# A change to a kernel

A Trainium2 kernel in raw Bass. Each change is traced through the code before it is run; then its result is given, and at the end why.

## The kernel

This version passes the check below. Parts that the changes do not touch are left out, as marked.

~~~python
from contextlib import ExitStack
import concourse.bass as bass
from concourse import mybir
F32 = mybir.dt.float32
F32R = mybir.dt.float32r
BF16 = mybir.dt.bfloat16
I32 = mybir.dt.int32
U8 = mybir.dt.uint8
ALU = mybir.AluOpType
ACT = mybir.ActivationFunctionType
AX_X = mybir.AxisListType.X
P = 128
D = 256
KT = D // P
EPS = 1e-5
BIG = 1e30
NT = 7
CK = NT * P
HK = CK // 2
H0, DH0 = 16, 64
H1, DH1 = 16, 16
HPT = P // DH1
# ... lines 23 to 25 left out
EA = E1 + NS1
GR, TG, TE = 4, 2, 8
NST, DTR = 16, 64
def build(nc, t, out, stop=9):
    with ExitStack() as top:
        def sb(name, shape, dt=F32, ctx=top):
            return ctx.enter_context(nc.sbuf_tensor(name, shape, dt))
        ps = top.enter_context(nc.psum_tensor("ps", [P, 8, 512], F32))
        named = {}
        def sem(name):
            if name not in named:
                named[name] = top.enter_context(nc.semaphore(name))
            return named[name]
        count = {}
        def link(eng, ins, name):
            count[name] = count.get(name, 0) + 1
            ins.then_inc(sem(name), 1)
            eng.wait_ge(sem(name), count[name])
        v = {}
        def keep(name, shape, dt=F32):
            v[name] = sb(name, shape, dt)
            return v[name]
# ... lines 48 to 94 left out
        def norm_scalar(act, n):
            act.wait_ge(sem("var_ready"), n + 1)
            nc.scalar.activation(sd[:, :], vare[:, :], ACT.Sqrt).then_inc(sem("sd_ready"), 1)
        def norm_tensor(pe, n):
            pe.wait_ge(sem("xn_ready"), n + 1)
            for k in range(KT):
                mm = nc.tensor.transpose(ps[:, 7, k * P:(k + 1) * P], xn[:, k * P:(k + 1) * P], ident[:, :])
            mm.then_inc(sem("xn_turned"), 1)
            pe.wait_ge(sem("xnT_ready"), n + 1)
# ... lines 104 to 121 left out
            v["wd"] = sb("wd", [P, EA, D], F32, experts)
# ... lines 123 to 127 left out
def finish(nc, sem, res, out, stages):
    with nc.Block() as block:
        @block.sync
        def _(sp):
            if stages < 6:
                for n, c in (("mix1_in", 32), ("w1_in", 16), ("w2_in", 16), ("b1_in", 16), ("router0_in", 48), ("late_in", 16 * 6), ("wx_in", 32), ("wd_in", 16 * (stages > 4))):
                    if c:
                        sp.wait_ge(sem(n), c)
            sp.wait_ge(sem("res_ready"), stages)
            sp.dma_start(out[:, :], res[:, :]).then_inc(sem("out_stored"), 16)
            sp.wait_ge(sem("out_stored"), 16)
def by_pair(x):
    return x[:, :, :].rearrange("p (m s) q -> p m s q", s=2)
def q_ps(ps):
    return ps[:, 0:2, :].rearrange("p b (m q) -> p (b m) q", q=P)
def stage_context(nc, t, sb, sem, link, ps, norms, v):
# ... lines 144 to 149 left out
    PIECES = H0
    FIRST = 6
    SCALE = DH0 ** -0.5
    W = H0 * DH0
    with ExitStack() as keep:
        U = sb("U", [P, H0, D], F32, keep)
        den = sb("den", [P, H0], F32, keep)
        with ExitStack() as loop:
# ... lines 158 to 160 left out
            qh = sb("qh", [P, H0, P], F32R, loop)
            ql = sb("ql", [P, H0, P], F32R, loop)
            K = sb("K", [P, H0, CK], F32R, loop)
# ... lines 164 to 183 left out
            UT = raw[:, 0:2 * D].rearrange("p (s k q) -> p s k q", s=2, k=KT)
            oT = raw[:, 2 * D:2 * D + H0 // 2 * P].rearrange("p (m q) -> p m q", q=P)
            S = [ps[:, 2 * i:2 * i + 2, 0:HK] for i in range(2)]
            pT_ps = ps[:, 4:6, :].rearrange("p b n -> p (b n)")[:, 0:CK]
            O = ps[:, 6, 0:D]
            halves = (slice(0, DH0), slice(DH0, P))
            def piece_bank(g, first):
                return 4 + g % 4 if first else 7
            def piece_of(g, s):
                return 2 * (g // 2) + s, slice((g % 2) * HK, (g % 2 + 1) * HK)
            with nc.Block() as block:
# ... lines 195 to 212 left out
                    def nought(x):
                        return v["zero"][:, 0:1].unsqueeze(2).broadcast_to([P, x.shape[1], x.shape[2]])
                    def split(raw, hi, lo, ready, n):
                        nc.gpsimd.tensor_tensor(hi[:, :, :], raw[:, :, :], nought(raw), ALU.add).then_inc(sem("split_hi"), 1)
                        pool.wait_ge(sem("split_hi"), n)
                        nc.gpsimd.tensor_tensor(lo[:, :, :], raw[:, :, :], hi[:, :, :].bitcast(F32),
                                                ALU.subtract).then_inc(sem(ready), 1)
# ... lines 220 to 261 left out
                def _(act):
# ... lines 263 to 275 left out
                    def high_parts(g, first=False):
                        for s in range(2):
                            h, cols = piece_of(g, s)
                            nc.scalar.copy(K[halves[s], h, cols], ps[halves[s], piece_bank(g, first), 0:HK]).then_inc(
                                sem("kh_ready"), 1)
                    def exp_step(u):
                        par, h, b = (u // H0) % 2, u % H0, u % 2
                        nc.scalar.activation(al[:, b:b + 1], nm[:, 1 - par, h:h + 1], ACT.Exp,
                                             bias=nm[:, par, h:h + 1], scale=-1.0)
                        nc.scalar.activation(prob[:, :, :], S[b], ACT.Exp, bias=nm[:, par, h:h + 1],
                                             scale=1.0, accum_out=rs[:, b:b + 1]).then_inc(sem("exp_done"), 1)
# ... lines 287 to 313 left out
                    def turned_sums(m):
                        act.wait_ge(sem("U_turned"), m + 1)
                        nc.scalar.copy(raw[:, 0:2 * D], ps[:, 7, :]).then_inc(sem("UT_ready"), 1)
# ... lines 317 to 321 left out
                def _(dve):
# ... lines 323 to 333 left out
                    ins.then_inc(sem("ql_ready"), 1)
                    def low_parts(g, first=False):
                        for s in range(2):
                            h, cols = piece_of(g, s)
                            ins = nc.vector.tensor_tensor(K[halves[1 - s], h, cols], ps[halves[s], piece_bank(g, first), 0:HK],
                                                          K[halves[s], h, cols].bitcast(F32), ALU.subtract)
                        ins.then_inc(sem("kl_ready"), 1)
                    def max_step(u):
                        nc.vector.tensor_reduce(nmx[:, :], S[u % 2], mybir.AxisListType.XY, ALU.max,
                                                negate=True).then_inc(sem("chunk_max"), 1)
                    def new_max(u):
                        par, h = (u // H0) % 2, u % H0
                        nc.vector.tensor_tensor(nm[:, par, h:h + 1], nm[:, 1 - par, h:h + 1], nmx[:, :],
                                                ALU.min).then_inc(sem("max_done"), 1)
# ... lines 348 to 382 left out
                    def scale_sums(m):
                        h = 2 * m
                        dve.wait_ge(sem("pv_free"), 2 + H0 * (chunks - 1) + h + 2)
                        link(dve, nc.vector.reciprocal(rden[:, h:h + 2], den[:, h:h + 2]), "post_chain")
                        nc.vector.tensor_scalar(U[:, h, :], U[:, h, :], rden[:, h:h + 1], None, ALU.mult)
                        nc.vector.tensor_scalar(U[:, h + 1, :], U[:, h + 1, :], rden[:, h + 1:h + 2], None,
                                                ALU.mult).then_inc(sem("U_scaled"), 1)
                    def outputs(m):
                        dve.wait_ge(sem("projected"), m + 1)
                        nc.vector.tensor_copy(oT[halves[0], m, :], ps[halves[0], 7, 0:P])
                        nc.vector.tensor_copy(oT[halves[1], m, :], ps[halves[0], 7, P:2 * P]).then_inc(sem("oT_ready"), 1)
                    with dve.Fori(0, last) as i:
                        round_of(i, False)
# ... lines 396 to 401 left out
                def _(pe):
# ... lines 403 to 410 left out
                    def piece(g, b, first=False):
                        m, n = g // 2, 0
                        for w, c in ((wkh, cTh[b]), (wkl, cTh[b]), (wkh, cTl[b])):
                            if first and g == 0 and n == KT:
                                pe.wait_ge(sem("wk_split"), 2)
                            if first and g == 0 and n == 2 * KT:
                                pe.wait_ge(sem("cT_ready"), 1)
                            for k in range(KT):
                                mm = nc.tensor.matmul(ps[:, piece_bank(g, first), 0:HK], w[:, k, m * P:(m + 1) * P],
                                                      c[:, k, (g % 2) * HK:(g % 2 + 1) * HK],
                                                      start=(n == 0), stop=(n == 3 * KT - 1))
                                n += 1
                        mm.then_inc(sem("piece_done"), 1)
                    def scores(u):
                        h, b = u % H0, u % 2
                        for half in range(2):
                            cols = slice(half * HK, (half + 1) * HK)
                            nc.tensor.matmul(S[b][:, half, :], qh[:, h, :], K[:, h, cols], start=True, stop=False)
                            mm = nc.tensor.matmul(S[b][:, half, :], ql[:, h, :], K[:, h, cols], start=False, stop=True)
                        mm.then_inc(sem("scores_done"), 1)
                    pe.wait_ge(sem("split_hi"), 1)
                    pe.wait_ge(sem("wkh_ready"), 1)
                    for g in range(PIECES):
                        if g >= 4:
                            pe.wait_ge(sem("kl_ready"), g - 3)
                        piece(g, 0, True)
                        if g == FIRST:
                            pe.wait_ge(sem("ql_doubled"), 1)
# ... lines 439 to 441 left out
                    def round_of(i, end):
                        for u in range(steps):
# ... lines 444 to 451 left out
                            if makes:
# ... lines 453 to 455 left out
                                piece(g, (c + 1) % 2)
                            if not (end and u + 2 >= steps):
                                if u % 2 == 0:
                                    pe.wait_ge(sem("kl_ready"), i * steps + ((u + 2) // H0 * PIECES + (u + 2) % H0 + 2))
                                scores(u + 2)
                            if not makes and g % 2 == 1 and g > 1:
                                project(g // 2 - 1)
                            if g == 0:
# ... lines 464 to 474 left out
                            mm.then_inc(sem("pv_done"), 1)
                            if not makes and g % 2 == 0 and g > 0:
                                turn(g // 2 - 1)
                    def turn(m):
                        if m == 0:
                            pe.wait_ge(sem("kl_ready"), PIECES * chunks)
                        else:
                            pe.wait_ge(sem("oT_ready"), m)
                        pe.wait_ge(sem("U_scaled"), m + 1)
                        for s in range(2):
                            for k in range(KT):
                                col = s * D + k * P
                                mm = nc.tensor.transpose(ps[:, 7, col:col + P], U[:, 2 * m + s, k * P:(k + 1) * P],
                                                         ident[:, :])
                        mm.then_inc(sem("U_turned"), 1)
                    def project(m):
                        if m == 0:
                            pe.wait_ge(sem("post_in"), 48)
                        pe.wait_ge(sem("UT_ready"), m + 1)
                        for s in range(2):
                            for k in range(KT):
                                mm = nc.tensor.matmul(ps[0:DH0, 7, s * P:(s + 1) * P],
                                                      wv[:, k, (2 * m + s) * DH0:(2 * m + s + 1) * DH0], UT[:, s, k, :],
                                                      start=(k == 0), stop=(k == KT - 1))
                        mm.then_inc(sem("projected"), 1)
                    with pe.Fori(0, last) as i:
                        round_of(i, False)
                    round_of(last, True)
                    pe.wait_ge(sem("consts_ready"), 1)
                    pe.wait_ge(sem("oT_ready"), H0 // 2 - 1)
                    nc.tensor.matmul(ps[:, 0, 0:D], ones[0:1, :], v["brow"][0:1, 0:D], start=True, stop=False)
                    for m in range(H0 // 2):
                        if m == H0 // 2 - 1:
# ... lines 508 to 513 left out
def stage_mix1(nc, t, sb, sem, link, ps, norms, v):
    norm_vector, norm_scalar, norm_tensor = norms
    res, xnT, ident = v["res"], v["xnT"], v["ident"]
    wg, wu, wd, below = v["wg"], v["wu"], v["wd"], v["below"]
    FACTOR = 2.5
    EB = 4
    blocks = [range(e, min(e + EB, EA)) for e in range(0, EA, EB)]
    with ExitStack() as own:
        sc = sb("f_sc", [P, E1], F32, own)
        ch = sb("f_ch", [P, E1], F32, own)
        best = sb("f_best", [P, GR, 8], F32, own)
        gs = sb("f_gs", [P, GR], F32, own)
        gsel = sb("f_gsel", [P, GR], F32, own)
        grank = sb("f_grank", [P, GR], F32, own)
        gw = sb("f_gw", [P, GR, GR], F32, own)
        gt = sb("f_gt", [P, GR, GR], F32, own)
        top = sb("f_top", [P, TE], F32, own)
        over = sb("f_over", [P, E1], F32, own)
        same = sb("f_same", [P, E1], F32, own)
        PAD = E1 // 2
        run = [sb(f"f_run{i}", [P, PAD + E1], F32, own) for i in range(2)]
        sel = sb("f_sel", [P, E1], F32, own)
        one = sb("f_one", [P, 2], F32, own)
        comb = sb("f_comb", [P, EA], F32, own)
        gate = [sb(f"f_gate{i}", [P, EB * F1], F32, own) for i in range(2)]
        act_ = [sb(f"f_act{i}", [P, EB, P], F32, own) for i in range(2)]
        acc = [res[:, :], sb("f_acc", [P, D], F32, own)[:, :]]
        def y_of(n, j):
            return ps[:, 4 + 2 * (n % 2) + j // 2, (j % 2) * D:(j % 2 + 1) * D]
        with nc.Block() as block:
            @block.vector
            def _(dve):
                for i in range(2):
                    nc.vector.memset(run[i][:, 0:PAD], 0.0)
                norm_vector(dve, 5)
                def gated(n):
                    b, w = n % 2, len(blocks[n]) * P
                    dve.wait_ge(sem("gate_ready"), n + 1)
                    if n >= 2:
                        dve.wait_ge(sem("y5_part"), n - 1)
                    nc.vector.tensor_tensor(act_[b][:, :, :].rearrange("p e q -> p (e q)")[:, 0:w], gate[b][:, 0:w],
                                            ps[:, 2 + b, 0:w], ALU.mult).then_inc(sem("act_ready"), 1)
                dve.wait_ge(sem("logits1_exp"), 1)
                link(dve, nc.vector.tensor_scalar(sc[:, :], sc[:, :], 1.0, None, ALU.add), "mix1_chain")
                link(dve, nc.vector.reciprocal(sc[:, :], sc[:, :]), "mix1_chain")
                link(dve, nc.vector.tensor_tensor(ch[:, :], sc[:, :], v["br1"][:, :], ALU.add), "mix1_chain")
                for k in range(GR):
                    ins = nc.vector.max(best[:, k, :], ch[:, k * 8:(k + 1) * 8])
                link(dve, ins, "mix1_chain")
                link(dve, nc.vector.tensor_tensor(gs[:, :], best[:, :, 0], best[:, :, 1], ALU.add), "mix1_chain")
                rank_select(nc, dve, link, "mix1_chain", gs[:, :], GR, TG, gw[:, :, :], gt[:, :, :], grank[:, :],
                            gsel[:, :], below)
                link(dve, nc.vector.tensor_tensor(ch[:, :].rearrange("p (g e) -> p g e", g=GR),
                                                  ch[:, :].rearrange("p (g e) -> p g e", g=GR),
                                                  gsel[:, :].unsqueeze(2).broadcast_to([P, GR, E1 // GR]), ALU.mult), "mix1_chain")
                gated(0)
                link(dve, nc.vector.max(top[:, :], ch[:, :]), "mix1_chain")
                link(dve, nc.vector.tensor_scalar(run[0][:, PAD:], ch[:, :], top[:, TE - 1:TE], None, ALU.is_equal), "mix1_chain")
                link(dve, nc.vector.tensor_scalar(over[:, :], ch[:, :], top[:, TE - 1:TE], None, ALU.is_gt), "mix1_chain")
                nc.vector.tensor_reduce(one[:, 0:1], over[:, :], AX_X, ALU.add)
                nc.vector.tensor_copy(same[:, :], run[0][:, PAD:])
                a, shift = 0, 1
                while shift < E1:
                    link(dve, nc.vector.tensor_tensor(run[1 - a][:, PAD:], run[a][:, PAD:],
                                                      run[a][:, PAD - shift:PAD + E1 - shift], ALU.add), "mix1_chain")
                    a, shift = 1 - a, 2 * shift
                link(dve, nc.vector.tensor_scalar(sel[:, :], run[a][:, PAD:], one[:, 0:1], float(TE), ALU.add,
                                                  ALU.is_le), "mix1_chain")
                link(dve, nc.vector.tensor_tensor(sel[:, :], sel[:, :], same[:, :], ALU.mult), "mix1_chain")
                link(dve, nc.vector.tensor_tensor(sel[:, :], sel[:, :], over[:, :], ALU.add), "mix1_chain")
                gated(1)
                link(dve, nc.vector.tensor_tensor(sel[:, :], sel[:, :], sc[:, :], ALU.mult), "mix1_chain")
                link(dve, nc.vector.tensor_reduce(one[:, 0:1], sel[:, :], AX_X, ALU.add), "mix1_chain")
                link(dve, nc.vector.tensor_scalar(one[:, 0:1], one[:, 0:1], 1e-20, None, ALU.add), "mix1_chain")
                link(dve, nc.vector.reciprocal(one[:, 1:2], one[:, 0:1]), "mix1_chain")
                nc.vector.memset(comb[:, E1:EA], 1.0)
                nc.vector.tensor_scalar(comb[:, 0:E1], sel[:, :], one[:, 1:2], FACTOR, ALU.mult,
                                        ALU.mult).then_inc(sem("mix1_chain_done"), 1)
                dve.wait_ge(sem("mix1_chain_done"), 1)
                def add(n):
                    dve.wait_ge(sem("y5_part"), n + 1)
                    for j, e in enumerate(blocks[n]):
                        y, w = y_of(n, j), comb[:, e:e + 1]
                        if e == 1:
                            ins = nc.vector.tensor_scalar(acc[1], y, w, None, ALU.mult)
                        else:
                            if e > 1:
                                dve.wait_ge(sem("y5_added"), e - 1)
                            ins = nc.vector.scalar_tensor_tensor(acc[e % 2], y, w, acc[e % 2], ALU.mult, ALU.add)
                        ins.then_inc(sem("y5_added"), 1)
                for n in range(len(blocks)):
                    if n + 2 < len(blocks):
                        gated(n + 2)
                    add(n)
                dve.wait_ge(sem("y5_added"), EA)
                nc.vector.tensor_tensor(res[:, :], res[:, :], acc[1], ALU.add).then_inc(sem("res_ready"), 1)
            @block.scalar
            def _(act):
                norm_scalar(act, 5)
                act.wait_ge(sem("logits1_done"), 1)
                nc.scalar.activation(sc[:, :], ps[:, 6, 0:E1], ACT.Exp, scale=-1.0).then_inc(sem("logits1_exp"), 1)
                def silu(n):
                    b, w = n % 2, len(blocks[n]) * F1
                    act.wait_ge(sem("gu_done"), n + 1)
                    if n >= 2:
                        act.wait_ge(sem("act_ready"), n - 1)
                    nc.scalar.activation(gate[b][:, 0:w], ps[:, b, 0:w], ACT.Silu).then_inc(sem("gate_ready"), 1)
                for n in range(len(blocks)):
                    silu(n)
            @block.tensor
            def _(pe):
                norm_tensor(pe, 5)
                for k in range(KT):
                    mm = nc.tensor.matmul(ps[:, 6, 0:E1], xnT[:, k, :], v["wr1"][:, k, :], start=(k == 0), stop=(k == KT - 1))
                mm.then_inc(sem("logits1_done"), 1)
                pe.wait_ge(sem("mix1_in"), 32)
                pe.wait_ge(sem("wd_in"), 16)
                def gate_up(n):
                    if n >= 2:
                        pe.wait_ge(sem("act_ready"), n - 1)
                    for bank, m in ((n % 2, wg), (2 + n % 2, wu)):
                        for j, e in enumerate(blocks[n]):
                            for k in range(KT):
                                mm = nc.tensor.matmul(ps[:, bank, j * P:(j + 1) * P], m[:, k, e * F1:(e + 1) * F1],
                                                      xnT[:, k, :], start=(k == 0), stop=(k == KT - 1))
                    mm.then_inc(sem("gu_done"), 1)
                def down(n):
                    pe.wait_ge(sem("act_ready"), n + 1)
                    if n >= 2:
                        pe.wait_ge(sem("y5_added"), EB * (n - 1))
                    for j, e in enumerate(blocks[n]):
                        mm = nc.tensor.matmul(y_of(n, j), act_[n % 2][:, j, :], wd[:, e, :], start=True, stop=True)
                    mm.then_inc(sem("y5_part"), 1)
                gate_up(0)
                pe.wait_ge(sem("logits1_exp"), 1)
                for n in range(len(blocks)):
                    if n + 1 < len(blocks):
                        gate_up(n + 1)
                    down(n)
def stage_scan(nc, t, sb, sem, link, ps, norms, v):
    norm_vector, norm_scalar, norm_tensor = norms
    res, xn, xnT, ones, tri = v["res"], v["xn"], v["xnT"], v["ones"], v["tri"]
    LOG_EPS, CLAMP = -7.0, 20.0
    BD = 64
    NB = D // BD
    W = BD * NST
    with ExitStack() as own:
        ea = sb("e_ea", [P, D * NST], F32, own)
        dtT = sb("e_dtT", [DTR, P], F32, own)
        bc = sb("e_bc", [P, 2 * NST], F32, own)
        z = sb("e_z", [P, D], F32, own)
        pos = sb("e_pos", [P, D], F32, own)
        u = sb("e_u", [P, D], F32, own)
        s1 = sb("e_s", [P, D], F32, own)
        s2 = sb("e_s2", [P, D], F32, own)
        poly = sb("e_poly", [P, D], F32, own)
        delta = sb("e_delta", [P, D], F32, own)
        dx = sb("e_dx", [P, D], F32, own)
        y = sb("e_y", [P, D], F32, own)
        la = [sb(f"e_la{i}", [P, W], F32, own) for i in range(NB)]
        R = [sb(f"e_R{i}", [P, W], F32, own) for i in range(2)]
        inv = [sb(f"e_inv{i}", [P, W], F32, own) for i in range(2)]
        g = [sb(f"e_g{i}", [P, W], F32, own) for i in range(2)]
        def cn(x):
            return x.rearrange("p (c n) -> p c n", n=NST)
        def over_states(x):
            return x.unsqueeze(2).broadcast_to([P, BD, NST])
        def over_channels(x):
            return x.unsqueeze(1).broadcast_to([P, BD, NST])
        def bank2(n):
            return ps[:, n:n + 2, :].rearrange("p b n -> p (b n)")
        with nc.Block() as block:
            @block.sync
            def _(sp):
                sp.dma_start(ea[:, :], t["alog"].partition_broadcast(P)).then_inc(sem("alog_in"), 16)
                sp.dma_start(v["wu"][:, :, :], t["wu1"]).then_inc(sem("mix1_in"), 16)
                sp.dma_start(v["wd"][:, :, :], t["wd1"]).then_inc(sem("wd_in"), 16)
            @block.gpsimd
            def _(pool):
                def inputs(n):
                    b, cols = n % 2, slice(n * BD, (n + 1) * BD)
                    if n >= 2:
                        pool.wait_ge(sem("sum_done"), n - 1)
                    nc.gpsimd.tensor_tensor(cn(g[b][:, :]), over_states(dx[:, cols]), over_channels(bc[:, 0:NST]),
                                            ALU.mult).then_inc(sem("g_ready"), 1)
                pool.wait_ge(sem("dx_ready"), 1)
# ... lines 700 to 752 left out
                def decay(n):
                    if n < 2:
                        link(dve, nc.vector.tensor_tensor(cn(la[n][:, :]), over_states(delta[:, n * BD:(n + 1) * BD]),
                                                          cn(ea[:, n * W:(n + 1) * W]), ALU.mult), "scan_chain")
                    else:
                        dve.wait_ge(sem("la_product"), n - 1)
                    nc.vector.tensor_scalar(la[n][:, :], la[n][:, :], -1.0, LOG_EPS, ALU.mult, ALU.max).then_inc(sem("la_ready"), 1)
                def inputs(n):
                    b = n % 2
                    dve.wait_ge(sem("logR_done"), n + 1)
                    if n >= 2:
                        dve.wait_ge(sem("gi_ready"), n - 1)
                    nc.vector.tensor_scalar(inv[b][:, :], bank2(2 * b), -1.0, CLAMP, ALU.mult, ALU.min).then_inc(sem("neg_ready"), 1)
                def weighted(n):
                    b = n % 2
                    dve.wait_ge(sem("g_ready"), n + 1)
                    dve.wait_ge(sem("inv_ready"), n + 1)
                    nc.vector.tensor_tensor(g[b][:, :], g[b][:, :], inv[b][:, :], ALU.mult).then_inc(sem("gi_ready"), 1)
                def outputs(n):
                    b = n % 2
                    dve.wait_ge(sem("sum_done"), n + 1)
                    dve.wait_ge(sem("CR_ready"), n + 1)
                    link(dve, nc.vector.tensor_tensor(la[n][:, :], bank2(4 + 2 * b), R[b][:, :], ALU.mult), "scan_chain")
                    nc.vector.tensor_reduce(y[:, n * BD:(n + 1) * BD], cn(la[n][:, :]), AX_X, ALU.add).then_inc(sem("y4_ready"), 1)
                    dve.wait_ge(sem("y4_ready"), n + 1)
# ... lines 778 to 790 left out
            def _(pe):
# ... lines 792 to 798 left out
                mm.then_inc(sem("dt_done"), 1)
                nc.tensor.matmul(ps[:, 6, 0:D], ones[0:1, :], v["bdt"][:, :], start=True, stop=False)
                pe.wait_ge(sem("dtT_ready"), 1)
                nc.tensor.matmul(ps[:, 6, 0:D], dtT[:, :], v["wdt"][:, :], start=False, stop=True).then_inc(sem("z_done"), 1)
                pe.wait_ge(sem("bc_ready"), 1)
                pe.wait_ge(sem("absz_ready"), 1)
                def log_R(n):
                    pe.wait_ge(sem("la_ready"), n + 1)
                    if n >= 2:
                        pe.wait_ge(sem("R_ready"), n - 1)
                        pe.wait_ge(sem("neg_ready"), n - 1)
                    for k in range(2):
                        mm = nc.tensor.matmul(ps[:, 2 * (n % 2) + k, :], tri[:, :], la[n][:, k * 512:(k + 1) * 512],
                                              start=True, stop=True)
                    mm.then_inc(sem("logR_done"), 1)
                def sums(n):
                    pe.wait_ge(sem("gi_ready"), n + 1)
                    if n >= 2:
                        pe.wait_ge(sem("y4_ready"), n - 1)
                    for k in range(2):
                        mm = nc.tensor.matmul(ps[:, 4 + 2 * (n % 2) + k, :], tri[:, :], g[n % 2][:, k * 512:(k + 1) * 512],
                                              start=True, stop=True)
                    mm.then_inc(sem("sum_done"), 1)
# ... lines 822 to 827 left out
def stage_relu_context(nc, t, sb, sem, link, ps, norms, v):
# ... lines 829 to 832 left out
    with ExitStack() as own:
# ... lines 834 to 839 left out
        qh = sb("d_qh", [P, KT, P], F32R, own)
        ql = sb("d_ql", [P, KT, P], F32R, own)
        kT = sb("d_kT", [P, KT, CK], F32, own)
        kTh = sb("d_kTh", [P, KT, CK], F32R, own)
        kTl = sb("d_kTl", [P, KT, CK], F32R, own)
# ... lines 845 to 849 left out
        U = sb("d_U", [P, D], F32, own)
# ... lines 851 to 856 left out
        S = ps[:, 2:4, 0:HK]
        O = ps[:, 6, 0:D]
        KG = 2 * KT
        NG = (NT + 1) // 2
        KB = [7, 4, 5, 7]
        PG = [range(0, 4), range(4, NT)]
        def part(x, g):
            return x[:, g // 2, (g % 2) * HK:(g % 2 + 1) * HK]
        def tiles_of(n):
            return slice(2 * n, min(2 * n + 2, NT))
        with nc.Block() as block:
            @block.sync
            def _(sp):
                sp.dma_start(raw[1][:, :, :], t["ctxT"][1]).then_inc(sem("dctx_in1"), 16)
                for b in range(2):
                    sp.dma_start(mrow[b][:, :], t["mask"][b:b + 1, :]).then_inc(sem(f"dmask_in{b}"), 16)
                with sp.Fori(1, chunks // 2) as i:
                    for b in range(2):
                        sp.wait_ge(sem("ds_done"), i * 2 + (b - 1))
                        sp.dma_start(raw[b][:, :, :], t["ctxT"][bass.ds(i * 2 + b, 1)].rearrange(
                            "o p k n -> p (o k) n")).then_inc(sem(f"dctx_in{b}"), 16)
                        sp.dma_start(mrow[b][:, :], t["mask"][bass.ds(i * 2 + b, 1), :]).then_inc(sem(f"dmask_in{b}"), 16)
            @block.gpsimd
            def _(pool):
                def split_low(b):
                    nc.gpsimd.tensor_tensor(cTl[:, :, :], raw[b][:, :, :], cTh[:, :, :].bitcast(F32),
                                            ALU.subtract).then_inc(sem("dcTl_ready"), 1)
                def keys_low(g):
                    nc.gpsimd.tensor_tensor(part(kTl, g), part(kT, g), part(kTh, g).bitcast(F32),
                                            ALU.subtract).then_inc(sem("dkTl_ready"), 1)
                for g in range(KG):
                    pool.wait_ge(sem("dkTh_ready"), g + 1)
# ... lines 889 to 891 left out
                def round_of(i, end):
                    for b in range(2):
                        if end and b == 1:
                            break
                        for g in range(KG):
                            pool.wait_ge(sem("dkTh_ready"), i * (2 * KG) + (KG * (b + 1) + g + 1))
                            keys_low(g)
                        if not end:
                            pool.wait_ge(sem("dcTh_ready"), i * 2 + (b + 3))
                            split_low(b)
                with pool.Fori(0, last) as i:
                    round_of(i, False)
                round_of(last, True)
            @block.scalar
            def _(act):
                def keys(g):
                    nc.scalar.activation(part(kT, g), ps[:, g % 2, 0:HK], ACT.Relu, bias=bx[:, g // 2:g // 2 + 1],
                                         scale=1.0).then_inc(sem("dkT_ready"), 1)
                def split_high(b):
                    nc.scalar.copy(cTh[:, :, :], raw[b][:, :, :]).then_inc(sem("dcTh_ready"), 1)
# ... lines 912 to 920 left out
                def rows_high(b, n):
                    dst = kNh[b][:, tiles_of(n), :].rearrange("p a d -> p (a d)")
                    nc.scalar.copy(dst, ps[:, KB[n], 0:dst.shape[1]]).then_inc(sem("dkNh_ready"), 1)
                def exp_step(b):
                    nc.scalar.activation(al[:, b:b + 1], nm[:, 1 - b:2 - b], ACT.Exp, bias=nm[:, b:b + 1], scale=-1.0)
                    nc.scalar.activation(prob[:, :, :], S, ACT.Exp, bias=nm[:, b:b + 1], scale=1.0,
                                         accum_out=rs[:, b:b + 1]).then_inc(sem("dexp_done"), 1)
# ... lines 928 to 937 left out
                def round_of(i, end):
                    for b in range(2):
                        more = not (end and b == 1)
                        if more:
                            act.wait_ge(sem("dk_turned"), i * (2 * NG) + NG * (b + 1))
# ... lines 943 to 945 left out
                        if not end:
                            act.wait_ge(sem(f"dctx_in{b}"), i * 16 + 32)
                            split_high(b)
                        for n, tiles in enumerate(PG):
                            act.wait_ge(sem("dp_turned"), i * 4 + (2 * b + n + 1))
                            cols = slice(tiles[0] * P, (tiles[-1] + 1) * P)
                            nc.scalar.copy(pTh[:, cols], ps[:, 4 + n, 0:len(tiles) * P]).then_inc(sem("dpTh_ready"), 1)
                        if more:
                            for n in range(NG):
# ... lines 955 to 959 left out
                with act.Fori(0, last) as i:
                    round_of(i, False)
                round_of(last, True)
            @block.vector
            def _(dve):
# ... lines 965 to 969 left out
                dve.wait_ge(sem("dq_ready"), KT)
                link(dve, nc.vector.tensor_copy(qh[:, :, :], qT[:, :, :]), "relu_chain")
                nc.vector.tensor_tensor(ql[:, :, :], qT[:, :, :], qh[:, :, :].bitcast(F32),
                                        ALU.subtract).then_inc(sem("dq_split"), 1)
                def mask(b):
                    nc.vector.tensor_scalar(mneg[b][:, :], mrow[b][:, :], -BIG, None, ALU.mult).then_inc(sem("dmask_ready"), 1)
                def keys_high(g):
                    nc.vector.tensor_copy(part(kTh, g), part(kT, g)).then_inc(sem("dkTh_ready"), 1)
                def rows_low(b, n):
                    hi = kNh[b][:, tiles_of(n), :].rearrange("p a d -> p (a d)").bitcast(F32)
                    nc.vector.tensor_tensor(kNl[b][:, tiles_of(n), :].rearrange("p a d -> p (a d)"),
                                            ps[:, KB[n], 0:hi.shape[1]], hi, ALU.subtract).then_inc(sem("dkNl_ready"), 1)
                def chunk_max():
                    nc.vector.tensor_reduce(nmx[:, :], S, mybir.AxisListType.XY, ALU.max, negate=True).then_inc(sem("dchunk_max"), 1)
                def new_max(b):
                    nc.vector.tensor_tensor(nm[:, b:b + 1], nm[:, 1 - b:2 - b], nmx[:, :], ALU.min).then_inc(sem("dmax_done"), 1)
# ... lines 986 to 997 left out
                def round_of(i, end):
                    for b in range(2):
                        more = not (end and b == 1)
                        if more:
                            dve.wait_ge(sem("ds_done"), i * 2 + (b + 1))
                            dve.wait_ge(sem(f"dmask_in{1 - b}"), i * 16 + 16 * (b + 1))
                            mask(1 - b)
                            for g in range(KG):
                                dve.wait_ge(sem("dkT_ready"), i * (2 * KG) + (KG * (b + 1) + g + 1))
                                keys_high(g)
                        for n, tiles in enumerate(PG):
                            dve.wait_ge(sem("dpTh_ready"), i * 4 + (2 * b + n + 1))
                            cols = slice(tiles[0] * P, (tiles[-1] + 1) * P)
                            nc.vector.tensor_tensor(pTl[:, cols], ps[:, 4 + n, 0:len(tiles) * P],
                                                    pTh[:, cols].bitcast(F32), ALU.subtract).then_inc(sem("dpTl_ready"), 1)
                        if more:
                            dve.wait_ge(sem("dkNh_ready"), i * (2 * NG) + (NG * (b + 1) + 1))
# ... lines 1015 to 1024 left out
                        nc.vector.scalar_tensor_tensor(den[:, :], den[:, :], al[:, b:b + 1], rs[:, b:b + 1],
                                                       ALU.mult, ALU.add)
                        dve.wait_ge(sem("dpv_done"), i * 2 + (b + 1))
                        nc.vector.scalar_tensor_tensor(U[:, :], U[:, :], al[:, b:b + 1], O,
                                                       ALU.mult, ALU.add).then_inc(sem("du_free"), 1)
                with dve.Fori(0, last) as i:
                    round_of(i, False)
                round_of(last, True)
                dve.wait_ge(sem("du_free"), chunks + 2)
                link(dve, nc.vector.reciprocal(rden[:, :], den[:, :]), "relu_chain")
                nc.vector.scalar_tensor_tensor(res[:, :], U[:, :], rden[:, 0:1], res[:, :], ALU.mult,
                                               ALU.add).then_inc(sem("res_ready"), 1)
            @block.tensor
            def _(pe):
                def keys(g):
                    m, n = g // 2, 0
                    for w, c in ((wxh, cTh), (wxl, cTh), (wxh, cTl)):
                        for k in range(KT):
                            mm = nc.tensor.matmul(ps[:, g % 2, 0:HK], w[:, k, m * P:(m + 1) * P],
                                                  c[:, k, (g % 2) * HK:(g % 2 + 1) * HK],
                                                  start=(n == 0), stop=(n == 3 * KT - 1))
                            n += 1
                    mm.then_inc(sem("dk_done"), 1)
                def turn_keys(n):
                    for a, tile in enumerate(range(NT)[tiles_of(n)]):
                        for m in range(KT):
                            mm = nc.tensor.transpose(ps[:, KB[n], a * D + m * P:a * D + (m + 1) * P],
                                                     kT[:, m, tile * P:(tile + 1) * P], ident[:, :])
                    mm.then_inc(sem("dk_turned"), 1)
                def scores(b, low_parts):
                    for half in range(2):
                        cols = slice(half * HK, (half + 1) * HK)
                        nc.tensor.matmul(S[:, half, :], one_b[:, :], mneg[b][:, cols], start=True, stop=False)
                        for n, (q, c) in enumerate(((qh, kTh), (ql, kTh), (qh, kTl))):
                            if n == 2 and half == 0:
                                pe.wait_ge(sem("dkTl_ready"), low_parts)
                            for k in range(KT):
                                mm = nc.tensor.matmul(S[:, half, :], q[:, k, :], c[:, k, cols], start=False,
                                                      stop=(n == 2 and k == KT - 1))
                    mm.then_inc(sem("ds_done"), 1)
                pe.wait_ge(sem("wx_split"), 1)
                pe.wait_ge(sem("dcTl_ready"), 1)
                for g in range(KG):
                    if g == 2:
                        norm_tensor(pe, 3)
                        pe.wait_ge(sem("wx_in"), 32)
                        for m in range(KT):
                            for k in range(KT):
                                mm = nc.tensor.matmul(ps[:, 6, m * P:(m + 1) * P], wx[:, k, m * P:(m + 1) * P],
                                                      xnT[:, k, :], start=(k == 0), stop=(k == KT - 1))
                        mm.then_inc(sem("dq_done"), 1)
                    if g >= 2:
                        pe.wait_ge(sem("dkT_ready"), g - 1)
                    keys(g)
                pe.wait_ge(sem("dkT_ready"), KG)
                for n in range(NG):
                    if n == 3:
                        pe.wait_ge(sem("dkNl_ready"), 1)
                    turn_keys(n)
                pe.wait_ge(sem("dq_split"), 1)
                pe.wait_ge(sem("d_ones"), 1)
                pe.wait_ge(sem("dmask_ready"), 1)
                pe.wait_ge(sem("dkTh_ready"), KG)
                scores(0, KG)
                def round_of(i, end):
                    for b in range(2):
                        more = not (end and b == 1)
                        if more:
                            pe.wait_ge(sem("dcTl_ready"), i * 2 + (b + 2))
# ... lines 1094 to 1097 left out
                        pe.wait_ge(sem("dexp_done"), i * 2 + (b + 1))
                        for n, tiles in enumerate(PG):
                            pe.wait_ge(sem("dkNl_ready"), i * (2 * NG) + (NG * b + 2 + n))
                            for k in tiles:
# ... lines 1102 to 1128 left out
                with pe.Fori(0, last) as i:
                    round_of(i, False)
                round_of(last, True)
def rank_select(nc, dve, link, name, val, n, k, wins, ties, rank, sel, below):
    by_i = val.unsqueeze(2).broadcast_to([P, n, n])
    by_j = val.unsqueeze(1).broadcast_to([P, n, n])
    nc.vector.tensor_tensor(wins, by_j, by_i, ALU.is_gt)
    link(dve, nc.vector.tensor_tensor(ties, by_j, by_i, ALU.is_equal), name)
    link(dve, nc.vector.tensor_tensor(ties, ties, below[:, 0:n, 0:n], ALU.mult), name)
    link(dve, nc.vector.tensor_tensor(wins, wins, ties, ALU.add), name)
    link(dve, nc.vector.tensor_reduce(rank, wins, AX_X, ALU.add), name)
    link(dve, nc.vector.tensor_scalar(sel, rank, float(k), None, ALU.is_lt), name)
def stage_mix0(nc, t, sb, sem, link, ps, norms, v):
# ... lines 1142 to 1144 left out
    FT = F0 // P
    with ExitStack() as own:
# ... lines 1147 to 1157 left out
        with nc.Block() as block:
            @block.gpsimd
            def _(pool):
                pool.wait_ge(sem("wx_in"), 32)
                nc.gpsimd.tensor_copy(v["d_wxh"][:, :, :], v["wx"][:, :, :]).then_inc(sem("wxh_ready"), 1)
                pool.wait_ge(sem("wxh_ready"), 1)
                nc.gpsimd.tensor_tensor(v["d_wxl"][:, :, :], v["wx"][:, :, :], v["d_wxh"][:, :, :].bitcast(F32),
                                        ALU.subtract).then_inc(sem("wx_split"), 1)
                pool.wait_ge(sem("dctx_in0"), 16)
                nc.gpsimd.tensor_copy(v["d_cTh"][:, :, :], v["d_raw0"][:, :, :]).then_inc(sem("dcTh_ready"), 1)
                pool.wait_ge(sem("dcTh_ready"), 1)
                nc.gpsimd.tensor_tensor(v["d_cTl"][:, :, :], v["d_raw0"][:, :, :], v["d_cTh"][:, :, :].bitcast(F32),
                                        ALU.subtract).then_inc(sem("dcTl_ready"), 1)
            @block.vector
            def _(dve):
# ... lines 1173 to 1175 left out
                link(dve, nc.vector.tensor_tensor(lg[:, :], ps[:, 6, 0:E0], v["bg"][:, :], ALU.add), "mix0_chain")
                nc.vector.tensor_reduce(one[:, 0:1], lg[:, :], AX_X, ALU.max, negate=True).then_inc(sem("lmax0_ready"), 1)
                dve.wait_ge(sem("lexp0_ready"), 1)
                link(dve, nc.vector.reciprocal(one[:, 2:3], one[:, 1:2]), "mix0_chain")
# ... lines 1180 to 1187 left out
                def add(e):
                    dve.wait_ge(sem("y2_part"), e + 1)
                    y, w = ps[:, 4 + e % 2, 0:D], comb[:, e:e + 1]
                    if e == 1:
                        ins = nc.vector.tensor_scalar(acc[1], y, w, None, ALU.mult)
                    else:
                        if e > 1:
                            dve.wait_ge(sem("y2_added"), e - 1)
                        ins = nc.vector.scalar_tensor_tensor(acc[e % 2], y, w, acc[e % 2], ALU.mult, ALU.add)
                    ins.then_inc(sem("y2_added"), 1)
# ... lines 1198 to 1212 left out
                def rectified(e):
                    act.wait_ge(sem("h0_done"), e + 1)
                    if e >= 2:
                        act.wait_ge(sem("y2_part"), e - 1)
                    for f in range(FT):
                        ins = nc.scalar.activation(hT[e % 2][:, f, :], ps[:, e % 4, f * P:(f + 1) * P], ACT.Relu,
                                                   bias=b1[:, e * FT + f:e * FT + f + 1], scale=1.0)
                    ins.then_inc(sem("hT0_ready"), 1)
# ... lines 1221 to 1228 left out
            def _(pe):
# ... lines 1230 to 1234 left out
                def hidden(e):
                    if e >= 4:
                        pe.wait_ge(sem("hT0_ready"), e - 3)
                    for f in range(FT):
                        for k in range(KT):
                            mm = nc.tensor.matmul(ps[:, e % 4, f * P:(f + 1) * P], w1[:, k, e, f * P:(f + 1) * P],
                                                  xnT[:, k, :], start=(k == 0), stop=(k == KT - 1))
                    mm.then_inc(sem("h0_done"), 1)
                def down(e):
                    pe.wait_ge(sem("hT0_ready"), e + 1)
                    if e >= 2:
                        pe.wait_ge(sem("y2_added"), e - 1)
                    for f in range(FT):
                        mm = nc.tensor.matmul(ps[:, 4 + e % 2, 0:D], hT[e % 2][:, f, :], w2[:, e * FT + f, :],
                                              start=(f == 0), stop=(f == FT - 1))
                    mm.then_inc(sem("y2_part"), 1)
# ... lines 1251 to 1254 left out
                for e in range(E0):
# ... lines 1256 to 1260 left out
                    if e == 5:
                        pe.wait_ge(sem("combT_ready"), 1)
                        nc.tensor.matmul(ps[:, 7, 0:D], combT[:, :], v["b2"][:, :], start=True, stop=True).then_inc(sem("y2_done"), 1)
def stage_band(nc, t, sb, sem, link, ps, norms, v):
    norm_vector, norm_scalar, norm_tensor = norms
    res, xnT, ident, ones, row0, hmask, dist = (v[n] for n in ("res", "xnT", "ident", "ones", "row0", "hmask", "dist"))
    SCALE = DH1 ** -0.5
    MAX_W, MIN_W = 120.0, 24.0
    with ExitStack() as own:
# ... lines 1270 to 1286 left out
        def part(x, m):
            return x[:, m * HPT:(m + 1) * HPT, :]
        def heads(x, m):
            return x[:, m * HPT:(m + 1) * HPT]
        def by_head(x):
            return x.rearrange("p (h d) -> p h d", h=H1)
        with nc.Block() as block:
# ... lines 1294 to 1312 left out
            def _(pool):
                pool.wait_ge(sem("s1_max"), 1)
                nc.gpsimd.tensor_tensor(part(s, 0), part(s, 0), heads(mx, 0).unsqueeze(2).broadcast_to([P, HPT, P]),
                                        ALU.subtract).then_inc(sem("s1_shifted0"), 1)
# ... lines 1317 to 1382 left out
            def _(act):
                norm_scalar(act, 1)
                act.wait_ge(sem("band_in"), 112)
                nc.scalar.activation(sg[:, 0:1], v["alpha"][:, :], ACT.Exp, scale=-1.0).then_inc(sem("ea_ready"), 1)
                act.wait_ge(sem("signal_ready"), 1)
                nc.scalar.activation(sg[:, 7:8], sg[:, 6:7], ACT.Exp, scale=-1.0).then_inc(sem("es_ready"), 1)
                for m, shifted in enumerate(("s1_shifted0", "s1_shifted")):
                    act.wait_ge(sem(shifted), 1)
                    nc.scalar.activation(part(s, m), part(s, m), ACT.Exp).then_inc(sem(f"p1_ready{m}"), 1)
                act.wait_ge(sem("p1_turned"), 1)
                nc.scalar.copy(sT[:, 0:8, :], ps[:, 2:4, :].rearrange("p b (h q) -> p (b h) q", h=4)).then_inc(sem("p1T_a"), 1)
            @block.tensor
            def _(pe):
# ... lines 1396 to 1398 left out
                for k in range(KT):
                    nc.tensor.matmul(ps[:, 6, 0:1], ones[:, :], flu[:, k:k + 1], start=(k == 0), stop=(k == KT - 1))
                nc.tensor.matmul(ps[:, 6, 1:2], row0[:, :], flu[:, 0:1], start=True, stop=True).then_inc(sem("fluct_sum"), 1)
                for w, col in ((v["aq"], 0), (v["ak"], D)):
                    for m in range(KT):
# ... lines 1404 to 1446 left out
def layout(inputs):
    import numpy as np
    a = {k: np.asarray(x) for k, x in inputs.items()}
    def rows(w):
        return w.reshape(w.shape[0] // P, P, -1).transpose(1, 0, 2)
    def cols(b):
        return b.reshape(-1, P).T
    def side_by_side(routed, shared):
        return rows(np.concatenate([a[routed].reshape(E1 * F1, D), a[shared]], 0).T)
# ... lines 1456 to 1484 left out
def kernel(**inputs):
# ... lines 1486 to 1492 left out
    for name, a in arrays.items():
        t[name] = nc.dram_tensor(f"in_{name}", a.shape, _mybir.dt.from_np(a.dtype), kind="ExternalInput").ap()
    out = nc.dram_tensor("out", (P, D), F32, kind="ExternalOutput").ap()
# ... lines 1496 to 1499 left out
~~~

## The check

Each version is built for the chip and then run in the instruction-level simulator with its race detector on. The run must end, and the outputs must be finite and agree with the reference within bounds. A version can fail by a data race, a semaphore race, a deadlock, NaN or inf, wrong values, a read of memory that it has not written, or a refusal by the build. The simulator fills memory that was never written with NaN and refuses most reads of bytes that still belong to an earlier tile. The race detector takes semaphore waits and drains, with what follows from them, as order. Queue order serves between TensorE's matmuls and transposes, except in the row-tile case below; on another engine it does not order a compute instruction's write after an earlier compute instruction's read, whatever the distance. It also counts as data races, when nothing orders them, two engines on one PSUM bank and 32-partition quadrant, reads included; two matmuls from different row tiles of one tiling mode into one bank and quadrant; and two Pool instructions in which different Q7 cores both read or both write the same 16 partitions, the cores being counted from each operand's start partition. A wait on an engine's compute instruction covers its earlier compute instructions. Most reads of SBUF or PSUM bytes last written under another tensor's name are refused, padding included.

## Change 1, to the kernel above

~~~diff
--- before.py
+++ after.py
@@ -550,7 +550,7 @@
                     b, w = n % 2, len(blocks[n]) * P
                     dve.wait_ge(sem("gate_ready"), n + 1)
                     if n >= 2:
-                        dve.wait_ge(sem("y5_part"), n - 1)
+                        dve.wait_ge(sem("y5_part"), EB // 2 * (n - 1))
                     nc.vector.tensor_tensor(act_[b][:, :, :].rearrange("p e q -> p (e q)")[:, 0:w], gate[b][:, 0:w],
                                             ps[:, 2 + b, 0:w], ALU.mult).then_inc(sem("act_ready"), 1)
                 dve.wait_ge(sem("logits1_exp"), 1)
@@ -591,8 +591,9 @@
                                         ALU.mult).then_inc(sem("mix1_chain_done"), 1)
                 dve.wait_ge(sem("mix1_chain_done"), 1)
                 def add(n):
-                    dve.wait_ge(sem("y5_part"), n + 1)
                     for j, e in enumerate(blocks[n]):
+                        if j % 2 == 0:
+                            dve.wait_ge(sem("y5_part"), e // 2 + 1)
                         y, w = y_of(n, j), comb[:, e:e + 1]
                         if e == 1:
                             ins = nc.vector.tensor_scalar(acc[1], y, w, None, ALU.mult)
@@ -602,9 +603,9 @@
                             ins = nc.vector.scalar_tensor_tensor(acc[e % 2], y, w, acc[e % 2], ALU.mult, ALU.add)
                         ins.then_inc(sem("y5_added"), 1)
                 for n in range(len(blocks)):
+                    add(n)
                     if n + 2 < len(blocks):
                         gated(n + 2)
-                    add(n)
                 dve.wait_ge(sem("y5_added"), EA)
                 nc.vector.tensor_tensor(res[:, :], res[:, :], acc[1], ALU.add).then_inc(sem("res_ready"), 1)
             @block.scalar
@@ -643,7 +644,8 @@
                         pe.wait_ge(sem("y5_added"), EB * (n - 1))
                     for j, e in enumerate(blocks[n]):
                         mm = nc.tensor.matmul(y_of(n, j), act_[n % 2][:, j, :], wd[:, e, :], start=True, stop=True)
-                    mm.then_inc(sem("y5_part"), 1)
+                        if j % 2 == 1:
+                            mm.then_inc(sem("y5_part"), 1)
                 gate_up(0)
                 pe.wait_ge(sem("logits1_exp"), 1)
                 for n in range(len(blocks)):
@@ -1052,12 +1054,13 @@
                                                      kT[:, m, tile * P:(tile + 1) * P], ident[:, :])
                     mm.then_inc(sem("dk_turned"), 1)
                 def scores(b, low_parts):
-                    for half in range(2):
-                        cols = slice(half * HK, (half + 1) * HK)
+                    halves = [slice(half * HK, (half + 1) * HK) for half in range(2)]
+                    for half, cols in enumerate(halves):
                         nc.tensor.matmul(S[:, half, :], one_b[:, :], mneg[b][:, cols], start=True, stop=False)
-                        for n, (q, c) in enumerate(((qh, kTh), (ql, kTh), (qh, kTl))):
-                            if n == 2 and half == 0:
-                                pe.wait_ge(sem("dkTl_ready"), low_parts)
+                    for n, (q, c) in enumerate(((qh, kTh), (ql, kTh), (qh, kTl))):
+                        if n == 2:
+                            pe.wait_ge(sem("dkTl_ready"), low_parts)
+                        for half, cols in enumerate(halves):
                             for k in range(KT):
                                 mm = nc.tensor.matmul(S[:, half, :], q[:, k, :], c[:, k, cols], start=False,
                                                       stop=(n == 2 and k == KT - 1))
~~~

### Trace

1. The hunks in order.
 - `gated`: the wait on `y5_part` goes from `n - 1` to `EB // 2 * (n - 1)`; it guards `act_[n % 2]`.
 - `add`: one wait per block becomes a wait at each even `j`, for `e // 2 + 1`; PSUM banks 4 to 7.
 - Vector main loop: `add(n)` now precedes `gated(n + 2)`.
 - `down`: the `y5_part` increment moves into the `j` loop, at odd `j`.
 - `scores` in `stage_relu_context`: the half loop moves inside the term loop; banks 2 and 3, `kTh`, `kTl`, `mneg`, `dkTl_ready`.

2. Counting `y5_part`. `EB = 4`, so a full block increments at j=1 and j=3, twice. After `down(0)` the value is 2, after `down(1)` it is 4, after `down(6)` it is 14. All increments come from TensorE matmuls, which the Trainium skill's TensorE page says start and complete in program order. A value therefore names one particular matmul, and no other increment can meet the same wait.

3. `gated(n)` overwrites `act_[n % 2]`, which `down(n - 2)` read. At n=2 the wait is 2, which is the j=3 matmul of `down(0)`. At n=5 it is 8, the end of `down(3)`. At n=8 it is 14, the end of `down(6)`. Blocks 0 to n-2 are never the short tail block, so the factor 2 is exact. Left at `n - 1` this wait alone would name an earlier matmul; the new factor makes it name the last one of `down(n - 2)`.

4. `add` for full blocks. Block 0: e=0 waits for 1 (set by j=1), e=2 waits for 2 (set by j=3). Block 1: e=4 waits for 3, e=6 for 4. Block 5: e=20 waits for 11; five earlier blocks gave 10, and j=1 gives 11. Odd `j` reads the output covered by its even predecessor's wait, since the increment sits on the odd matmul and the even one completed before it. The values are right.

5. Does VectorE now read a bank that TensorE is still writing? `y_of` uses bank `4 + 2 * (n % 2) + j // 2`. For block 0, j=0,1 are in bank 4 and j=2,3 in bank 5. After the j=1 increment, TensorE writes bank 5 while VectorE reads bank 4. The pairing of increments matches the pairing in banks exactly. Next, `gate_up(n + 2)` writes banks 0 to 3 only, and `down(n + 1)` the other pair. `down(n + 2)` returns to this pair after `y5_added >= EB * (n + 1)`, which covers every add of block n. No two engines meet in a bank.

6. The two matmuls sharing a bank both have `start=True, stop=True`. The second clears written bits over the bank, not data, and neither result is accumulated on later. Values stay intact.

7. Can the new order `add(n)`, `gated(n + 2)` form a cycle? VectorE runs gated(0), gated(1), add(0), gated(2), add(1), gated(3), and so on.
 - add(0) needs `down(0)`, which needs `act_ready` 1 from gated(0), after `gate_up(1)`, which has no wait of its own.
 - gated(2) needs `gate_ready` 3, hence `gate_up(2)`, which needs `act_ready` 1; `silu(2)` needs 1 as well. Both are met.
 - add(1) needs `down(1)`, which follows `gate_up(2)` and needs `act_ready` 2, from gated(1).
 - gated(3) needs `gate_up(3)` at `act_ready` 2, and `y5_part` 4 from `down(1)`.
 - In general add(n) needs `down(n)`: `gate_up(n + 1)` needs `act_ready` n, `down(n)` needs `act_ready` n+1 and `y5_added` 4(n-1). VectorE has already issued gated(n+1) and add(n-2) at that point.
 Every wait points backwards, so full blocks do not block each other.

8. The reordered Vector work also leaves `gate` and banks 2, 3 safe: `silu(n)` and `gate_up(n)` still wait for `act_ready` n-1, which gated(n-2) sets after its reads. `acc[e % 2]` keeps its `y5_added >= e - 1` wait.

9. The tail block. `E1` is 32, since `ch` is cut into `GR = 4` groups of 8. `EA = E1 + NS1`; the value of `NS1` stands in left-out lines. With NS1=2, block 8 has e=32,33; j=1 takes `y5_part` from 16 to 17, and e=32 waits for 32 // 2 + 1 = 17. That fits. With an odd `NS1` the last even `j` would have no odd partner, its increment would never come, and `add` would wait for ever. No printed line gives the parity. The `min(e + EB, EA)` permits a short block without saying which length. This stays an open dependency, not a printed fault.

10. `scores`, accumulation. `S[:, 0, :]` is bank 2 and `S[:, 1, :]` bank 3, 448 fp32 columns each. The mask matmul with `start=True` runs first in each bank. The Trainium skill's PSUM page states that the clear covers only the bank holding the output, so the bank-3 start does not disturb bank 2. Within each bank the order of additions is unchanged: mask, qh·kTh, ql·kTh, qh·kTl. `stop` falls on the last term of each half.

11. `scores`, waits. The `dkTl_ready` wait stands before any `kTl` read for either half. Half 1's mask and `kTh` terms now run before it. Did that wait shelter bank 3? Both readers, `chunk_max` and the `prob` activation, take `S` whole, and the old code already wrote bank 2 before the wait, so whatever guarded bank 2 guards bank 3. For `kTh`, the prologue has `pe.wait_ge(sem("dkTh_ready"), KG)`, covering all four parts. The matching wait in `round_of` is among left-out lines. `mneg[b]` is written by a single instruction for all columns, so `dmask_ready` covers both halves.

12. Does holding at n=2 with both halves pending create a cycle? `dkTl_ready` comes from GpSimd after `dkTh_ready`, from VectorE, and neither needs `ds_done` of these scores. The old code stopped at the same count inside half 0. The last `mm` is half 1, n=2, k=1, the final matmul of all, so `ds_done` covers both banks. The local list `halves` clashes with no name used inside this function.

13. Weighing. No printed line yields a failure. The riskiest new access is VectorE reading a pair of outputs while `down` is still running; it is closed by `j // 2` in `y_of` matching the increment at `j % 2 == 1`. What remains is the parity of `NS1` (a hang if odd) and the unseen `dkTh_ready` count in the rounds. The forecast is a pass.

Verdict before the run: it passes the check (chance of passing: 80 in 100).

### Result

The version passed the check.

## Why change 1 passed

A near version failed with a data race:

~~~text
PsumBankConflict: PSUM bank conflict (core 0): DVE READ(ps) and the earlier PE WRITE(ps) both use PSUM bank 4, partitions 0-31, and nothing orders them: the earlier instruction is PE instruction #9952 and engine DVE is only synchronized with PE instructions through #9951.
Prior Instruction I-6976 :  PE Matmult out=[dt.float32@ps_set+2304:[[4096, 128], [1, 256]]] in=[dt.float32@wd_set+256:[[8704, 128], [1, 256]], dt.float32@f_act0_set+128:[[512, 128], [1, 128]]] start_tensor_calc=True stop_tensor_calc=True tile_size=(128, 128) tile_position=(0, 0)  update:S[y5_part]++1
[cut]
~~~

From that version to this one (the hunks that bear on the fault; 2 others are left out):

~~~diff
--- before.py
+++ after.py
@@ -593,5 +593,6 @@
                 def add(n):
                     for j, e in enumerate(blocks[n]):
-                        dve.wait_ge(sem("y5_part"), e + 1)
+                        if j % 2 == 0:
+                            dve.wait_ge(sem("y5_part"), e // 2 + 1)
                         y, w = y_of(n, j), comb[:, e:e + 1]
                         if e == 1:
@@ -643,6 +644,7 @@
                         pe.wait_ge(sem("y5_added"), EB * (n - 1))
                     for j, e in enumerate(blocks[n]):
-                        nc.tensor.matmul(y_of(n, j), act_[n % 2][:, j, :], wd[:, e, :], start=True,
-                                         stop=True).then_inc(sem("y5_part"), 1)
+                        mm = nc.tensor.matmul(y_of(n, j), act_[n % 2][:, j, :], wd[:, e, :], start=True, stop=True)
+                        if j % 2 == 1:
+                            mm.then_inc(sem("y5_part"), 1)
                 gate_up(0)
                 pe.wait_ge(sem("logits1_exp"), 1)
~~~

The easiest place to break was VectorE reading a down-projection output while TensorE still writes its neighbour in the same PSUM bank. `y_of` puts j=0,1 in bank `4 + 2 * (n % 2)` and j=2,3 in the next one. The version increments `y5_part` only `if j % 2 == 1:`, and `add` waits at even `j` for `e // 2 + 1`, so for e=0 the wait of 1 is met only when both matmuls of bank 4 are done.

The near version incremented after every matmul and waited `e + 1`. VectorE could then read the even half of a bank while the odd matmul was outstanding. The message shows this: a DVE read of bank 4 against a PE write at offset 2304, that is 256 columns into bank 4, from `wd_set+256` (e=1) and `f_act0_set+128` (j=1), with DVE synchronized only through the instruction before. The read is likely that of e=0.

The deciding rule is that two engines on one bank and quadrant must be ordered even at disjoint columns. It comes from the check and the message, and the Trainium skill's PSUM page states it too. The factor `EB // 2` in `gated` keeps its wait on the last matmul of `down(n - 2)` under the halved count.

On a chip. No chip run of this version is shown, and a pass in the simulator leaves that open.

The trace in hindsight. The forecast was right. Step 5 decided it: it matched `j % 2 == 1` to the bank pairs of `y_of`, the boundary the near version crossed. Recounted: `y5_part` 2, 4 and 14 after blocks 0, 1 and 6; waits 2, 8 and 14 in `gated`; 11 for e=20.

Step 7 holds: before add(n) VectorE has issued gated(n+1) and every add up to add(n-1), so add(n-2), which `down(n)` needs, is among them.

Step 9 rested on left-out lines: `NS1` is not printed. The run ended, so the tail block does not leave a wait unmet. Step 11 rested on an unseen `dkTh_ready` wait in the rounds; no race was reported there, which settles that doubt for the simulator.

To carry over. When a semaphore between TensorE and a VectorE reader of PSUM is made finer, check that each increment falls on the last matmul into a bank, not on the last into the columns read, and recount every other wait on that semaphore.
